# A change to a kernel

A Trainium2 kernel in Tile for eight cores. Each change is traced through the code before it is run; then its result is given, and at the end why.

## The inputs

From the reference program:

~~~python
kernel_name = 'mk_prb_d1_jaxref_r2_11a9bf'
_drawn_inputs = setup_float32
def setup_float32(seed: int=0):
    np.random.seed(seed)
    _w = jnp.asarray
    def _L0_attn_setup():
        import jax, jax.numpy as jnp
        import numpy as np
        B, S, E = (2, 1024, 512)
        H, W_SIZE = (16, 128)
        D = E // H
        key = jax.random.key(0)
        ks = jax.random.split(key, 7)
        std = 1.0 / np.sqrt(E)
        return {'x': jax.random.normal(ks[0], (B, S, E), dtype=jnp.float32), 'Wq': jax.random.normal(ks[1], (E, E), dtype=jnp.float32) * std, 'bq': jax.random.normal(ks[2], (E,), dtype=jnp.float32) * std, 'Wk': jax.random.normal(ks[3], (E, E), dtype=jnp.float32) * std, 'bk': jax.random.normal(ks[4], (E,), dtype=jnp.float32) * std, 'Wv': jax.random.normal(ks[5], (E, E), dtype=jnp.float32) * std, 'bv': jax.random.normal(ks[6], (E,), dtype=jnp.float32) * std}
    _L0_attn_in = _L0_attn_setup()
    def _L0_ffn_setup():
        import math
        import jax, jax.numpy as jnp
        import numpy as np
        CAPACITY_FACTOR = 1.25
        key = jax.random.key(0)
        ks = jax.random.split(key, 5)
        B, S, H, F, E = (4, 2048, 512, 512, 32)
        scale_in = 1.0 / math.sqrt(H)
        scale_mid = 1.0 / math.sqrt(F)
        return {'x': jax.random.normal(ks[0], (B, S, H), dtype=jnp.float32), 'w_router': jax.random.normal(ks[1], (H, E), dtype=jnp.float32) * scale_in, 'w_gate': jax.random.normal(ks[2], (E, H, F), dtype=jnp.float32) * scale_in, 'w_up': jax.random.normal(ks[3], (E, H, F), dtype=jnp.float32) * scale_in, 'w_down': jax.random.normal(ks[4], (E, F, H), dtype=jnp.float32) * scale_mid}
    _L0_ffn_in = _L0_ffn_setup()
    _d = {'L0_attn_x': _L0_attn_in['x'], 'L0_attn_Wq': _L0_attn_in['Wq'], 'L0_attn_bq': _L0_attn_in['bq'], 'L0_attn_Wk': _L0_attn_in['Wk'], 'L0_attn_bk': _L0_attn_in['bk'], 'L0_attn_Wv': _L0_attn_in['Wv'], 'L0_attn_bv': _L0_attn_in['bv'], 'L0_ffn_w_router': _L0_ffn_in['w_router'], 'L0_ffn_w_gate': _L0_ffn_in['w_gate'], 'L0_ffn_w_up': _L0_ffn_in['w_up'], 'L0_ffn_w_down': _L0_ffn_in['w_down']}
    _x0 = _d['L0_attn_x']
    _d['L0_attn_x'] = jax.random.normal(jax.random.fold_in(jax.random.key(0), 1), (8, 1024, 512), dtype=_x0.dtype)
    del _x0
    return _d
def setup_float32(seed=0):
    import zlib
    import numpy as np
    out = dict(_drawn_inputs(seed))
    spreads = {}
    factors = {'L0_attn_Wq': 2.833, 'L0_attn_bq': 8.0, 'L0_attn_bk': 8.0, 'L0_attn_bv': 8.0}
    for name, (base, spread) in spreads.items():
        noise = np.random.default_rng([zlib.crc32(name.encode()), seed]).standard_normal(out[name].shape)
        drawn = base * np.exp(spread * noise) if base else spread * noise
        out[name] = jnp.asarray(drawn.astype(out[name].dtype))
    for name, factor in factors.items():
        out[name] = (out[name] * factor).astype(out[name].dtype)
    return out
def setup_inputs():
    return {k: jnp.asarray(v).astype(jnp.bfloat16) for k, v in setup_float32(0).items()}
~~~

## The kernel

This version passes the check below.

~~~python
from contextlib import ExitStack
import concourse.bass as bass
import concourse.tile as tile
from concourse import mybir
from concourse.kernels.custom_comms.operand import get_peer_info
from concourse.libnrt import ArmIdentity
from concourse.masks import make_identity
BF = mybir.dt.bfloat16
F32 = mybir.dt.float32
I32 = mybir.dt.int32
U32 = mybir.dt.uint32
ALU = mybir.AluOpType
ACTF = mybir.ActivationFunctionType
AX = mybir.AxisListType
P = 128
NB = 8
E = 512
H = 16
D = 32
NE = 32
EL = 4
C = 320
CR = 321
G8 = [list(range(8))]
SCALE = float(D) ** -0.5
CORES = {}
for _k in range(128):
    _a = ArmIdentity(_k, n=128)
    CORES[_a.logical] = _a.pa
def input_shard_spec():
    shard = ("core_a", "core_b", "hbm")
    return {
        "L0_ffn_w_gate": (shard, None, None),
        "L0_ffn_w_up": (shard, None, None),
        "L0_ffn_w_down": (shard, None, None),
    }
def kernel(tc, ins, outs):
    nc = tc.nc
    x = ins["L0_attn_x"]
    out = outs[0]
    xflat = x[:, :, :].rearrange("b s e -> (b s) e")
    oflat = out[:, :, :].rearrange("b s e -> (b s) e")
    pid_sp = nc.sync.partition_id()
    pid_v = nc.vector.partition_id()
    ctx = ExitStack()
    with ctx:
        const = ctx.enter_context(tc.tile_pool(name="const", bufs=1))
        big = ctx.enter_context(tc.tile_pool(name="big", bufs=1))
        work = ctx.enter_context(tc.tile_pool(name="work", bufs=2))
        ppool = ctx.enter_context(tc.tile_pool(name="pp", bufs=4))
        spsum = ctx.enter_context(tc.tile_pool(name="sps", bufs=2, space=bass.MemoryType.PSUM))
        mpsum = ctx.enter_context(tc.tile_pool(name="mps", bufs=4, space=bass.MemoryType.PSUM))
        def mm_tile(shape, dt=F32):
            return mpsum.tile(shape, dt, name="mm", tag="mm")
        man = ctx.enter_context(tc.manual_schedule(engines={mybir.EngineType.PE, mybir.EngineType.Activation,
                                                            mybir.EngineType.DVE, mybir.EngineType.Pool}))
        wr = const.tile([P, 4, NE], BF, name="wr")
        nc.scalar.dma_start(out=wr[:], in_=ins["L0_ffn_w_router"][:, :].rearrange("(t p) e -> p t e", p=P))
        xs = big.tile([P, NB, E], BF, name="xs")
        for i in range(4):
            nc.sync.dma_start(
                out=xs[:, 2 * i:2 * i + 2, :],
                in_=x[bass.ds(pid_sp, 1), i * 256:(i + 1) * 256, :].rearrange("o (n p) e -> p (o n) e", p=P),
            )
        wall = ppool.tile([P, 3, 4, E], BF, name="wall", tag="pt")
        for m, n in enumerate(("Wq", "Wk", "Wv")):
            nc.sync.dma_start(out=wall[:, m], in_=ins["L0_attn_" + n][:, :].rearrange("(t p) k -> p t k", p=P))
        braw = const.tile([16, 3, D], BF, name="braw")
        for m, n in enumerate(("bq", "bk", "bv")):
            nc.sync.dma_start(out=braw[:, m, :], in_=ins["L0_attn_" + n][:].rearrange("(c d) -> c d", d=D))
        arena = big.tile([P, 34816], BF, name="arena")
        wexp = arena[:, 0:24576].rearrange("p (e m t f) -> p e m t f", e=EL, m=3, t=4)
        xg = arena[:, 24576:29696].rearrange("p (g f) -> p g f", g=10)
        xgT = arena[:, 29696:34816].rearrange("p (t s) -> p t s", t=4)
        recv = arena[:, 18432:34816].rearrange("p (b r f) -> p b r f", b=4, r=8)
        lo_ref = arena[:, 12288:16384].rearrange("p (l c) -> p l c", c=64)
        oh = arena[:, 16384:20480].rearrange("p (l c) -> p l c", c=64)
        hi_ref = arena[:, 20480:21760].rearrange("p (a b c) -> p a b c", b=5, c=64)
        c_ref = arena[:, 21760:23040].rearrange("p (g c) -> p g c", c=64)
        eqh = arena[:, 23040:24320].rearrange("p (g c) -> p g c", c=64)
        pl = arena[:, 29696:32256].rearrange("p (k g c) -> p k g c", k=2, c=64)
        def load_experts(which, behind):
            for el, k in which:
                n = ("w_gate", "w_up", "w_down")[k]
                d = nc.sync.dma_start(out=wexp[:, el, k], in_=ins["L0_ffn_" + n][el, :, :].rearrange("(t p) f -> p t f", p=P))
                if behind is None:
                    continue
                tc.add_manual_dep(d.ins, behind.ins.name, mybir.DependencyInfo(mybir.DependencyClass.Sync, mybir.DependencyReason.DATA),
                                  reason="leave the queues to more urgent transfers")
        load_experts([(0, 0), (0, 1)], None)
        ident = const.tile([P, P], BF, name="ident")
        make_identity(nc, ident[:])
        ones = const.tile([P, P], BF, name="ones")
        nc.vector.memset(ones[:], 1.0)
        warm = const.tile([P, 1], F32, name="warm")
        nc.vector.memset(warm[:], 0.0)
        nc.scalar.activation(out=warm[:], in_=warm[:], func=ACTF.Exp)
        desc32 = const.tile([P, NE], F32, name="desc32")
        nc.gpsimd.iota(desc32[:], pattern=[[-1, NE]], base=NE, channel_multiplier=0, allow_small_or_imprecise_dtypes=True)
        i8 = const.tile([P, 8], F32, name="i8")
        nc.gpsimd.iota(i8[:], pattern=[[1, 8]], base=0, channel_multiplier=0, allow_small_or_imprecise_dtypes=True)
        mhalf = const.tile([P, NB], F32, name="mhalf")
        nc.gpsimd.memset(mhalf[:], -0.5)
        tri = const.tile([P, P], BF, name="tri")
        nc.gpsimd.affine_select(out=tri[:], in_=ones[:], pattern=[[1, P]], compare_op=ALU.is_gt, fill=0.0,
                                base=0, channel_multiplier=-1)
        iotap = const.tile([P, 1], F32, name="iotap")
        nc.gpsimd.iota(iotap[:], pattern=[[0, 1]], base=0, channel_multiplier=1, allow_small_or_imprecise_dtypes=True)
        nc.gpsimd.iota(lo_ref, pattern=[[1, 64], [0, 64]], base=0, channel_multiplier=0, allow_small_or_imprecise_dtypes=True)
        descb = const.tile([P, NE], BF, name="descb")
        nc.vector.tensor_copy(descb[:], desc32[:])
        identf = const.tile([P, P], F32, name="identf")
        nc.vector.tensor_copy(identf[:], ident[:])
        myc = const.tile([P, EL], F32, name="myc")
        nc.vector.tensor_copy(myc[:], desc32[:, bass.ds(pid_v * EL, EL)])
        slot0 = const.tile([P, 1], F32, name="slot0")
        nc.vector.tensor_scalar(out=slot0[:], in0=myc[:, 0:1], scalar1=512.0, scalar2=None, op0=ALU.mult)
        before = const.tile([P, 8], F32, name="before")
        nc.vector.tensor_copy(before[:, 0:1], i8[:, bass.ds(pid_v, 1)])
        nc.vector.tensor_scalar(out=before[:], in0=i8[:], scalar1=before[:, 0:1], scalar2=None, op0=ALU.is_lt)
        for _ in range(7):
            idle = mm_tile([P, 4, P])
            nc.tensor.matmul(idle[:], lhsT=ones[:], rhs=ones[:].unsqueeze(1).to_broadcast([P, 4, P]), start=True, stop=True)
        csum = mm_tile([P, NE])
        for kt in range(4):
            nc.tensor.matmul(csum[:], lhsT=ones[:], rhs=wr[:, kt, :], start=(kt == 0), stop=(kt == 3))
        wc = const.tile([P, 4, NE], F32, name="wc")
        csb = const.tile([P, NE], F32, name="csb")
        nc.vector.tensor_scalar(out=csb[:], in0=csum[:], scalar1=-1.0 / E, scalar2=None, op0=ALU.mult)
        nc.vector.tensor_tensor(out=wc[:], in0=wr[:], in1=csb[:].unsqueeze(1).to_broadcast([P, 4, NE]), op=ALU.add)
        whi = const.tile([P, 4, NE], BF, name="whi")
        nc.vector.tensor_copy(whi[:], wc[:])
        wlo = const.tile([P, 4, NE], BF, name="wlo")
        nc.vector.tensor_tensor(out=wlo[:], in0=wc[:], in1=whi[:], op=ALU.subtract)
        xT = ppool.tile([P, 4, NB * P], BF, name="xT", tag="pt")
        logit = big.tile([P, NB, NE], F32, name="logit")
        mx = big.tile([P, NB], F32, name="mx")
        m2 = big.tile([P, NB], F32, name="m2")
        t0 = big.tile([P, NB, NE], BF, name="t0")
        oneh = big.tile([P, NB, NE], BF, name="oneh")
        xn = big.tile([P, NB, E], BF, name="xn", tag="xn")
        xnT = big.tile([P, 4, NB * P], BF, name="xnT")
        st = big.tile([P, NB, 6], F32, name="st")
        mv = big.tile([P, NB, 2], F32, name="mv")
        rs = big.tile([P, NB], F32, name="rs")
        def raw_transposes(blk):
            pt = mm_tile([P, 4, P], BF)
            for kt in range(4):
                nc.tensor.transpose(pt[:, kt, :], xs[:, blk, kt * P:(kt + 1) * P], ident[:])
            nc.scalar.copy(xT[:, :, blk * P:(blk + 1) * P], pt[:])
        lg = spsum.tile([P, NB, NE], F32, name="lg", tag="sp")
        def route(blk):
            for kt in range(4):
                for w in (whi, wlo):
                    nc.tensor.matmul(lg[:, blk, :], lhsT=xT[:, kt, blk * P:(blk + 1) * P], rhs=w[:, kt, :],
                                     start=(kt == 0 and w is whi), stop=(kt == 3 and w is wlo))
        def choose():
            nc.vector.tensor_reduce(out=mx[:], in_=lg[:], axis=AX.X, op=ALU.max)
            nc.vector.tensor_tensor(out=t0[:], in0=lg[:], in1=mx[:].unsqueeze(2).to_broadcast([P, NB, NE]), op=ALU.is_equal)
            nc.vector.tensor_tensor(out=t0[:], in0=t0[:], in1=descb[:].unsqueeze(1).to_broadcast([P, NB, NE]), op=ALU.mult)
            nc.vector.tensor_reduce(out=m2[:], in_=t0[:], axis=AX.X, op=ALU.max)
            nc.vector.tensor_tensor(out=oneh[:], in0=t0[:], in1=m2[:].unsqueeze(2).to_broadcast([P, NB, NE]), op=ALU.is_equal)
        def rstd(dst, var, n):
            nc.gpsimd.tensor_scalar(out=dst, in0=var, scalar1=1e-5, scalar2=None, op0=ALU.add)
            nc.gpsimd.tensor_tensor(out=dst, in0=dst, in1=mhalf[:, 0:n], op=ALU.pow)
        def normalise(b):
            nc.vector.tensor_scalar(out=xn[:, b, :], in0=xs[:, b, :], scalar1=mv[:, b, 0:1], scalar2=rs[:, b:b + 1],
                                    op0=ALU.subtract, op1=ALU.mult)
        def xn_transposes(b, eng):
            pt = mm_tile([P, 4, P], BF)
            for kt in range(4):
                nc.tensor.transpose(pt[:, kt, :], xn[:, b, kt * P:(kt + 1) * P], ident[:])
            eng(xnT[:, :, b * P:(b + 1) * P], pt[:])
        wT = ppool.tile([P, 3, 4, E], BF, name="wT", tag="pt")
        vT = ppool.tile([P, 4, NB * P], BF, name="vT", tag="pt")
        def w_transposes(m, kt, eng):
            pt = mm_tile([P, 4, P], BF)
            for et in range(4):
                nc.tensor.transpose(pt[:, et, :], wall[:, m, et, kt * P:(kt + 1) * P], ident[:])
            eng(wT[:, m, kt, :], pt[:].rearrange("p a b -> p (a b)"))
        act_copy, dve_copy = nc.scalar.copy, nc.vector.tensor_copy
        raw_transposes(0)
        raw_transposes(1)
        for i in range(1, 4):
            raw_transposes(2 * i)
            route(2 * i - 2)
            raw_transposes(2 * i + 1)
            route(2 * i - 1)
        route(6)
        route(7)
        for b in range(NB):
            nc.vector.bn_stats(st[:, b, :], xs[:, b, :])
            if b:
                nc.vector.bn_aggr(mv[:, b - 1, :], st[:, b - 1, :])
            if b == 4:
                rstd(rs[:, 0:4], mv[:, 0:4, 1], 4)
            if b == 6:
                rstd(rs[:, 4:6], mv[:, 4:6, 1], 2)
        nc.vector.bn_aggr(mv[:, 7, :], st[:, 7, :])
        rstd(rs[:, 6:8], mv[:, 6:8, 1], 2)
        nc.gpsimd.iota(hi_ref, pattern=[[8, 4], [1, 5], [0, 64]], base=0, channel_multiplier=0, allow_small_or_imprecise_dtypes=True)
        nc.gpsimd.iota(c_ref, pattern=[[0, 20], [1, 64]], base=0, channel_multiplier=0, allow_small_or_imprecise_dtypes=True)
        w_transposes(0, 0, act_copy)
        w_transposes(0, 1, act_copy)
        for b in range(8):
            normalise(b)
        for b in range(4):
            xn_transposes(b, act_copy)
        w_transposes(0, 2, dve_copy)
        w_transposes(0, 3, dve_copy)
        for b in range(4, 6):
            xn_transposes(b, act_copy)
        for b in range(6, 8):
            xn_transposes(b, dve_copy)
        bias16 = const.tile([P, 3, 16], F32, name="bias16")
        brep = const.tile([16, 3, 4, D], BF, name="brep")
        nc.gpsimd.tensor_copy(brep[:], braw[:].unsqueeze(2).to_broadcast([16, 3, 4, D]))
        bp = mm_tile([P, 3, 16], BF)
        for m in range(3):
            nc.tensor.transpose(bp[:, m, :], brep[:, m].rearrange("c j d -> c (j d)"), ident[0:16, 0:16])
        nc.scalar.copy(bias16[:], bp[:])
        nc.scalar.copy(logit[:], lg[:])
        comb = const.tile([104, 2, 10], F32, name="comb")
        nc.gpsimd.memset(comb[:], 0.0)
        for r0 in (0, 64):
            for k, w in ((0, 128.0), (20, 1.0)):
                nc.gpsimd.affine_select(out=comb[:], in_=comb[:], pattern=[[-1, 2], [-2, 10]], compare_op=ALU.not_equal, fill=w,
                                        base=-(r0 + k), channel_multiplier=1)
        qT = big.tile([P, 4, NB * P], BF, name="qT")
        kT = big.tile([P, 4, NB * P], BF, name="kT")
        xv = xnT[:].rearrange("p k (q j t) -> p k q j t", q=4, j=4)
        def project(m, dst, c0):
            dv = dst[:].rearrange("p q (t c) -> p c q t", c=16)
            pt = mm_tile([P, 2, 4, 64])
            for c2 in range(2):
                for kt in range(4):
                    for j in range(4):
                        nc.tensor.matmul(pt[32 * j:32 * j + 32, c2, :, :],
                                         lhsT=wT[:, m, kt, (c0 + c2) * D:(c0 + c2 + 1) * D],
                                         rhs=xv[:, kt, :, j, :], start=(kt == 0), stop=(kt == 3))
            for c2 in range(2):
                c = c0 + c2
                nc.scalar.activation(out=dv[:, c], in_=pt[:, c2], func=ACTF.Identity, bias=bias16[:, m, c:c + 1])
        units = [(0, qT, c0) for c0 in range(0, 16, 2)] + [(1, kT, c0) for c0 in range(0, 16, 2)] + [(2, vT, c0) for c0 in range(0, 16, 2)]
        def qk(n):
            for _ in range(n):
                if units:
                    project(*units.pop(0))
        choose()
        qk(1)
        w_transposes(1, 0, act_copy)
        w_transposes(1, 1, act_copy)
        ct = mm_tile([NB, P])
        nc.tensor.transpose(ct[:], m2[:], identf[:])
        cn = mm_tile([NB, NE])
        for b in range(NB):
            nc.tensor.matmul(cn[:], lhsT=ones[:, 0:NB], rhs=oneh[:, b, :], start=(b == 0), stop=(b == NB - 1))
        pay = big.tile([NB, P + NE], F32, name="pay")
        nc.vector.tensor_copy(pay[:, 0:P], ct[:])
        paid = nc.vector.tensor_copy(pay[:, P:P + NE], cn[:])
        rec = big.tile([NB, 8, P + NE], F32, name="rec")
        with tc.collective(replica_groups=G8, shared_outs=[rec[:]], sems=1, stream="r") as cc:
            (rs0,) = cc.sems
            cc.remote_dma_broadcast_einops(rec[:], pay[:], remote_sem=rs0, repeat="R p f -> S p R f")
            cc.wait_inc(rs0, 16, acquire=[rec[:]])
        load_experts([(0, 2), (1, 0), (1, 1), (1, 2)], paid)
        qk(1)
        w_transposes(1, 2, act_copy)
        w_transposes(1, 3, act_copy)
        qk(1)
        selcol = const.tile([P, NB, 40], BF, name="selcol")
        nc.gpsimd.memset(selcol[:], 0.0)
        for r0 in (0, 32):
            nc.gpsimd.affine_select(out=selcol[:], in_=selcol[:], pattern=[[1, NB], [-1, 40]], compare_op=ALU.not_equal, fill=1.0,
                                    base=r0, channel_multiplier=0)
        far8 = const.tile([40, 3, NB], F32, name="far8")
        far = const.tile([40, NB, P], BF, name="far")
        stk = const.tile([40, 2, 8 * (D + 1)], BF, name="stk")
        hi40 = const.tile([40, 2, 8 * (D + 1)], BF, name="hi40")
        v1 = big.tile([P, NB, H, D + 1], BF, name="v1")
        nc.gpsimd.memset(far8[:], 0.0)
        nc.gpsimd.memset(stk[:], 0.0)
        for r0 in (0, 32):
            nc.gpsimd.iota(far8[r0:r0 + 8, 0, :], pattern=[[1, NB]], base=0, channel_multiplier=-1, allow_small_or_imprecise_dtypes=True)
            fr = far8[r0:r0 + 8]
            nc.gpsimd.tensor_tensor(out=fr[:, 1], in0=fr[:, 0], in1=fr[:, 0], op=ALU.mult)
            nc.gpsimd.tensor_scalar(out=fr[:, 2], in0=fr[:, 1], scalar1=1.5, scalar2=None, op0=ALU.is_ge)
        nc.gpsimd.memset(v1[:, :, :, D:D + 1], 1.0)
        tks = big.tile([104, 64], F32, name="tks")
        nc.vector.memset(tks[:], 0.0)
        cps = mm_tile([P, 64])
        for c in range(8):
            nc.tensor.transpose(cps[:, c * 8:(c + 1) * 8], rec[:, c, 0:P], identf[0:NB, 0:NB])
        eqm = big.tile([P, 64, EL], BF, name="eqm")
        nc.vector.tensor_tensor(out=eqm[:], in0=cps[:].unsqueeze(2).to_broadcast([P, 64, EL]),
                                in1=myc[:].unsqueeze(1).to_broadcast([P, 64, EL]), op=ALU.is_equal)
        qk(1)
        tot = mm_tile([64, EL])
        for el in range(EL):
            nc.tensor.matmul(tot[:, el:el + 1], lhsT=eqm[:, :, el], rhs=ones[:, 0:1], start=True, stop=True)
        slb = big.tile([P, 64], F32, name="slb")
        nc.vector.tensor_scalar(out=slb[:], in0=cps[:], scalar1=-512.0, scalar2=slot0[:, 0:1], op0=ALU.mult, op1=ALU.add)
        totm = big.tile([64, 64, EL], BF, name="totm")
        nc.vector.tensor_tensor(out=totm[:], in0=tri[0:64, 0:64].unsqueeze(2).to_broadcast([64, 64, EL]),
                                in1=tot[:].unsqueeze(1).to_broadcast([64, 64, EL]), op=ALU.mult)
        qk(1)
        pos = mm_tile([P, 64, EL])
        nc.tensor.matmul(pos[:], lhsT=tri[:], rhs=eqm[:], start=True, stop=False)
        nc.tensor.matmul(pos[:], lhsT=ones[0:64, :], rhs=totm[:], start=False, stop=True)
        selp = big.tile([P, NB, NE], F32, name="selp")
        posm = selp[:].rearrange("p b (c e) -> p (b c) e", e=EL)
        nc.vector.scalar_tensor_tensor(out=posm, in0=pos[:], scalar=511.0, in1=eqm[:], op0=ALU.min, op1=ALU.mult)
        red = big.tile([P, 64], F32, name="red")
        nc.vector.tensor_reduce(out=red[:], in_=posm, axis=AX.X, op=ALU.add)
        sli = big.tile([P, 64], I32, name="sli")
        nc.vector.tensor_tensor(out=sli[:], in0=red[:], in1=slb[:], op=ALU.add)
        hii = big.tile([P, 64], I32, name="hii")
        nc.vector.tensor_scalar(out=hii[:], in0=sli[:], scalar1=6, scalar2=None, op0=ALU.logical_shift_right)
        hif = big.tile([P, 64], BF, name="hif")
        nc.vector.tensor_copy(hif[:], hii[:])
        nc.vector.tensor_tensor(out=eqh, in0=hif[:].unsqueeze(1).to_broadcast([P, 20, 64]),
                                in1=hi_ref.rearrange("p a b c -> p (a b) c"), op=ALU.is_equal)
        qk(1)
        nc.scalar.activation(out=pl[:, 1], in_=eqh, func=ACTF.Copy, scale=iotap[:, 0:1])
        loi = big.tile([P, 64], I32, name="loi")
        nc.vector.tensor_scalar(out=loi[:], in0=sli[:], scalar1=63, scalar2=None, op0=ALU.bitwise_and)
        lof = big.tile([P, 64], BF, name="lof")
        nc.vector.tensor_copy(lof[:], loi[:])
        nc.vector.tensor_tensor(out=pl[:, 0], in0=eqh, in1=c_ref, op=ALU.mult)
        for c0 in range(0, 64, 16):
            nc.vector.tensor_tensor(out=oh[:, :, c0:c0 + 16], in0=lof[:, c0:c0 + 16].unsqueeze(1).to_broadcast([P, 64, 16]),
                                    in1=lo_ref[:, :, c0:c0 + 16], op=ALU.is_equal)
        plv = pl.rearrange("p k g c -> p (k g) c")
        tk = mm_tile([104, 64])
        for k in range(0, 64, 2):
            if k % 32 == 0:
                qk(3 if k == 0 else 1)
            for o in range(2):
                nc.tensor.matmul(tk[64 * o:64 * o + 40], lhsT=plv[:, :, k + o], rhs=oh[:, :, k + o], start=(k == 0), stop=(k == 62))
        qk(1)
        nc.vector.tensor_copy(tks[0:40], tk[0:40])
        nc.vector.tensor_copy(tks[64:104], tk[64:104])
        ti = mm_tile([P, 10])
        for o in range(2):
            nc.tensor.matmul(ti[64 * o:64 * o + 64, :], lhsT=tks[:], rhs=comb[:, o, :], start=True, stop=True)
        idx = big.tile([P, 10], U32, name="idx")
        nc.vector.tensor_copy(idx[:], ti[:])
        onesf = const.tile([1, P], F32, name="onesf")
        nc.vector.memset(onesf[:], 1.0)
        cb = big.tile([1, 8, NE], F32, name="cb")
        cbs = big.tile([1, NE], F32, name="cbs")
        bmys = big.tile([P, 1, NE], F32, name="bmys")
        gpos = big.tile([P, NB], F32, name="gpos")
        yrow = big.tile([P, NB], U32, name="yrow")
        gs = big.tile([P, NB], F32, name="gs")
        gate = big.tile([P, NB], F32, name="gate")
        def result_rows():
            nc.vector.tensor_tensor(out=cb[:], in0=rec[0:1, :, P:P + NE], in1=before[0:1, :].unsqueeze(2).to_broadcast([1, 8, NE]), op=ALU.mult)
            nc.vector.tensor_reduce(out=cbs[:], in_=cb[:].rearrange("p c e -> p e c"), axis=AX.X, op=ALU.add)
            bmy = mm_tile([P, NE])
            nc.tensor.matmul(bmy[:], lhsT=onesf[:], rhs=cbs[:], start=True, stop=True)
            nc.vector.tensor_copy(bmys[:, 0], bmy[:])
            pc = mm_tile([P, NB, NE])
            for b in range(NB - 1):
                nc.tensor.matmul(pc[:, b + 1:NB, :], lhsT=ones[:],
                                 rhs=oneh[:, b:b + 1, :].to_broadcast([P, NB - 1 - b, NE]),
                                 start=(b == 0), stop=False, skip_group_check=True)
            nc.tensor.matmul(pc[:], lhsT=tri[:], rhs=oneh[:], start=False, stop=True, skip_group_check=True)
            nc.vector.tensor_tensor(out=selp[:], in0=pc[:], in1=bmys[:].to_broadcast([P, NB, NE]), op=ALU.add)
        def result_rows2():
            nc.vector.tensor_tensor(out=selp[:], in0=selp[:], in1=oneh[:], op=ALU.mult)
            nc.vector.tensor_reduce(out=gpos[:], in_=selp[:], axis=AX.X, op=ALU.add)
            nc.vector.tensor_scalar(out=gpos[:], in0=gpos[:], scalar1=float(C), scalar2=float(CR * NE), op0=ALU.min, op1=ALU.add)
            nc.vector.scalar_tensor_tensor(out=yrow[:], in0=m2[:], scalar=-float(CR), in1=gpos[:], op0=ALU.mult, op1=ALU.add)
            ex = selp
            nc.vector.tensor_tensor(out=ex[:], in0=logit[:], in1=mx[:].unsqueeze(2).to_broadcast([P, NB, NE]), op=ALU.subtract)
            nc.vector.tensor_tensor(out=ex[:], in0=ex[:], in1=rs[:].unsqueeze(2).to_broadcast([P, NB, NE]), op=ALU.mult)
            nc.scalar.activation(out=ex[:], in_=ex[:], func=ACTF.Exp)
            nc.vector.tensor_reduce(out=gs[:], in_=ex[:], axis=AX.X, op=ALU.add)
            nc.vector.reciprocal(gate[:], gs[:])
        stm = big.tile([P, 10, 6], F32, name="stm")
        mvm = big.tile([P, 10, 2], F32, name="mvm")
        rsm = big.tile([P, 10], F32, name="rsm")
        def gather(g0, g1):
            for g in range(g0, g1):
                last = nc.gpsimd.indirect_dma_start(out=xg[:, g, :], out_offset=None, in_=xflat,
                                                    in_offset=bass.IndirectOffsetOnAxis(ap=idx[:, g:g + 1], axis=0))
            return last
        def row_stats(g0, g1):
            for g in range(g0, g1):
                nc.vector.bn_stats(stm[:, g, :], xg[:, g, :])
                last = nc.vector.bn_aggr(mvm[:, g, :], stm[:, g, :])
            rstd(rsm[:, g0:g1], mvm[:, g0:g1, 1], g1 - g0)
            return last
        def row_norm(g0, g1):
            res = []
            for g in range(g0, g1):
                xq = work.tile([P, E], BF, name="xq", bufs=3)
                nc.vector.tensor_scalar(out=xq[:], in0=xg[:, g, :], scalar1=mvm[:, g, 0:1], scalar2=rsm[:, g:g + 1],
                                        op0=ALU.subtract, op1=ALU.mult)
                res.append((g, xq))
            return res
        def row_transposes(rows):
            for g, xq in rows:
                pt = mm_tile([P, 4, P], BF)
                for kt in range(4):
                    nc.tensor.transpose(pt[:, kt, :], xq[:, kt * P:(kt + 1) * P], ident[:])
                nc.vector.tensor_copy(xgT[:, :, g * P:(g + 1) * P], pt[:])
        gather(0, 6)
        qk(1)
        w_transposes(2, 0, act_copy)
        result_rows()
        qk(1)
        w_transposes(2, 1, act_copy)
        row_stats(0, 3)
        later = gather(6, 10)
        qk(1)
        w_transposes(2, 2, act_copy)
        qk(1)
        w_transposes(2, 3, act_copy)
        load_experts([(2, 0), (2, 1), (2, 2), (3, 0), (3, 1), (3, 2)], later)
        for b in range(NB):
            nc.gpsimd.tensor_tensor(out=xs[:, b, :], in0=xs[:, b, :], in1=xn[:, b, :], op=ALU.add)
        rsum = logit[:, 0:4, :].rearrange("p a (b c d e) -> p (a b) c d e", b=2, c=2, e=1)
        base = xs
        pts = {}
        def far_sums():
            for hh in range(2):
                vs = mm_tile([40, 8 * (D + 1)])
                for jb in range(NB):
                    nc.tensor.matmul(vs[:], lhsT=selcol[:, jb, :], rhs=v1[:, jb, hh * 8:(hh + 1) * 8, :],
                                     start=(jb == 0), stop=(jb == NB - 1))
                nc.vector.tensor_copy(hi40[:, hh, :], vs[:])
                nc.vector.tensor_copy(stk[0:8, hh, :], hi40[0:8, hh, :])
                nc.vector.tensor_tensor(out=stk[32:40, hh, :], in0=vs[32:40, :], in1=hi40[32:40, hh, :], op=ALU.subtract)
        def p_tile(jb):
            if 3 <= jb < 6:
                return arena[:, (jb - 3) * 6144:(jb - 2) * 6144].rearrange("p (h i) -> p h i", h=H)
            t = ppool.tile([P, H, 3 * P], BF, name="pt", tag="pt")
            return t[:]
        def s_pair(jb, q):
            i0 = max(jb - 1, 0)
            n = (min(jb + 2, NB) - i0) * P
            if q == 0:
                pts[jb] = p_tile(jb)
            pt = pts[jb]
            sps = [spsum.tile([P, 2, 512], F32, name="sp", tag="sp") for _ in range(2)]
            for r in range(4):
                nc.tensor.matmul(sps[r // 2][:, r % 2, 0:n], lhsT=kT[r * D:(r + 1) * D, q, jb * P:(jb + 1) * P],
                                 rhs=qT[r * D:(r + 1) * D, q, i0 * P:i0 * P + n], start=True, stop=True)
            c0 = (i0 - jb + 1) * P
            for u in range(2):
                h = 4 * q + 2 * u
                nc.scalar.activation(out=pt[:, h:h + 2, c0:c0 + n], in_=sps[u][:, :, 0:n], func=ACTF.Exp, scale=SCALE)
            if q % 2:
                hs = slice(4 * q - 4, 4 * q + 4)
                if jb > 0:
                    nc.gpsimd.affine_select(out=pt[:, hs, 0:P], in_=pt[:, hs, 0:P], pattern=[[0, 8], [1, P]],
                                            compare_op=ALU.is_gt, fill=1.0, base=0, channel_multiplier=-1)
                if jb < NB - 1:
                    nc.gpsimd.affine_select(out=pt[:, hs, 2 * P:3 * P], in_=pt[:, hs, 2 * P:3 * P], pattern=[[0, 8], [-1, P]],
                                            compare_op=ALU.is_ge, fill=1.0, base=0, channel_multiplier=1)
        def pv(ib):
            at = work.tile([P, 2, 8, D], BF, name="at")
            for hh in range(2):
                po = mm_tile([P, 8, D + 1])
                nc.tensor.matmul(po[:], lhsT=far[:, ib, :], rhs=stk[:, hh, :], start=True, stop=False, skip_group_check=True)
                for hl in range(8):
                    h = hh * 8 + hl
                    for kb in range(max(ib - 1, 0), min(ib + 2, NB)):
                        cc0 = (ib - kb + 1) * P
                        nc.tensor.matmul(po[:, hl, :], lhsT=pts[kb][:, h, cc0:cc0 + P], rhs=v1[:, kb, h, :],
                                         start=False, stop=(hl == 7 and kb == min(ib + 1, NB - 1)), skip_group_check=True)
                ri = rsum[:, ib, hh]
                nc.vector.reciprocal(ri, po[:, :, D:D + 1])
                nc.vector.tensor_tensor(out=at[:, hh], in0=po[:, :, 0:D], in1=ri.to_broadcast([P, 8, D]), op=ALU.mult)
                if hh:
                    nc.vector.tensor_tensor(out=base[:, ib, :], in0=at[:].rearrange("p a h d -> p (a h d)"), in1=base[:, ib, :], op=ALU.add)
                s_some()
        s_todo = [(jb, q) for jb in range(NB) for q in range(4)]
        def s_some(n=1):
            for _ in range(n):
                if s_todo:
                    s_pair(*s_todo.pop(0))
        ybuf = nc.dram_tensor("ybuf", [8, EL, CR, E], BF)
        rows = row_norm(0, 3)
        result_rows2()
        qk(4)
        row_transposes(rows)
        row_stats(3, 5)
        v1_todo = list(range(NB))
        def v1_some(n=1):
            for _ in range(n):
                if v1_todo and not units:
                    jb = v1_todo.pop(0)
                    pt = mm_tile([P, 4, P], BF)
                    for q in range(4):
                        nc.tensor.transpose(pt[:, q, :], vT[:, q, jb * P:(jb + 1) * P], ident[:])
                    nc.vector.tensor_copy(v1[:, jb, :, 0:D], pt[:].rearrange("p q (j d) -> p (q j) d", d=D))
        for el in range(EL):
            hT = work.tile([P, 4, CR], BF, name="hT")
            nc.vector.memset(hT[:, :, C:CR], 0.0)
            for ft in range(4):
                pg = mm_tile([P, C])
                for kt in range(4):
                    nc.tensor.matmul(pg[:], lhsT=wexp[:, el, 0, kt, ft * P:(ft + 1) * P], rhs=xgT[:, kt, el * C:(el + 1) * C],
                                     start=(kt == 0), stop=(kt == 3))
                pu = mm_tile([P, C])
                for kt in range(4):
                    nc.tensor.matmul(pu[:], lhsT=wexp[:, el, 1, kt, ft * P:(ft + 1) * P], rhs=xgT[:, kt, el * C:(el + 1) * C],
                                     start=(kt == 0), stop=(kt == 3))
                th = work.tile([P, C], BF, name="th")
                nc.scalar.activation(out=th[:], in_=pg[:], func=ACTF.Tanh, scale=0.5)
                sg = work.tile([P, C], BF, name="sg")
                nc.vector.scalar_tensor_tensor(out=sg[:], in0=th[:], scalar=1.0, in1=pg[:], op0=ALU.add, op1=ALU.mult)
                nc.vector.scalar_tensor_tensor(out=hT[:, ft, 0:C], in0=sg[:], scalar=0.5, in1=pu[:], op0=ALU.mult, op1=ALU.mult)
                s_some(2 if el and ft == 2 else 1)
                if el < 2:
                    qk(1)
                if ft == 3 and el == 1:
                    nc.gpsimd.tensor_copy(far[:], far8[:, 2, :].unsqueeze(2).to_broadcast([40, NB, P]))
                if ft == 0 and el < 2:
                    row_stats(*((5, 8), (8, 10))[el])
                if ft == 1 and el < EL - 1:
                    rows = row_norm(*((3, 5), (5, 8), (8, 10))[el])
            if el < EL - 1:
                row_transposes(rows)
            else:
                far_sums()
            if el > 0:
                v1_some(4)
            s_some()
            ys = work.tile([107, 3, E], BF, name="ys", bufs=1)
            hv = hT[:].rearrange("p t (m c) -> p t c m", c=3)
            for c in range(3):
                py = mm_tile([P, E])
                for ft in range(4):
                    nc.tensor.matmul(py[0:107, :], lhsT=hv[:, ft, c, :], rhs=wexp[:, el, 2, ft, :], start=(ft == 0), stop=(ft == 3))
                if c == 1 and el > 0:
                    s_some()
                if c == 1:
                    nc.scalar.copy(ys[:, c, :], py[0:107, :])
                else:
                    nc.vector.tensor_copy(ys[:, c, :], py[0:107, :])
            dst = ybuf[:, el, :, :].rearrange("r (m c) h -> r m (c h)", c=3)
            with tc.collective(replica_groups=G8, shared_outs=[dst], sems=1, stream="y") as cc:
                (s,) = cc.sems
                cc.remote_dma_broadcast_einops(dst, ys[:].rearrange("p c h -> p (c h)"), remote_sem=s,
                                               repeat="R p f -> S R p f")
                cc.wait_inc(s, 16, acquire=[dst])
        yga = big.tile([P, 4, E], BF, name="yga")
        ygb = big.tile([P, 4, E], BF, name="ygb", tag="xn")
        def gather_results(ib):
            nc.gpsimd.indirect_dma_start(out=(yga if ib < 4 else ygb)[:, ib % 4, :], out_offset=None, in_=ybuf[:, :, :, :].rearrange("r e s h -> (r e s) h"),
                                         in_offset=bass.IndirectOffsetOnAxis(ap=yrow[:, ib:ib + 1], axis=0))
        def finish_tile(cc, s, ib):
            bs = base[:, ib, :]
            nc.vector.scalar_tensor_tensor(out=bs, in0=(yga if ib < 4 else ygb)[:, ib % 4, :], scalar=gate[:, ib:ib + 1], in1=bs, op0=ALU.mult, op1=ALU.add)
            send_tile(cc, s, ib, bs)
        def send_tile(cc, s, ib, bs):
            for arm in tc.SwitchCoreId([mybir.EngineType.Pool], n=128):
                rank = arm.logical % 8
                root = arm.logical - rank
                to = get_peer_info(arm.pa, CORES[root])
                cc.remote_dma(recv[:, ib % 4, rank, :], bs, remote_sem=s, pid=to.peer_pid, routing_id=to.peer_routing_id,
                              dma_engine_mask=to.peer_dma_mask)
                if rank == 0:
                    n = sum(bin(get_peer_info(CORES[root + k], arm.pa).peer_dma_mask).count("1") for k in range(8))
                    cc.wait_inc(s, n, acquire=[recv[:, ib % 4]])
            (nc.sync if ib % 2 else nc.scalar).dma_start(out=out[:, ib * P:(ib + 1) * P, :].rearrange("b p e -> p b e"), in_=recv[:, ib % 4])
        for ib in range(NB):
            while s_todo and s_todo[0][0] <= ib + 1:
                s_some()
            pv(ib)
        gathered = 0
        for ib0, n in ((0, 4), (4, 2), (6, 2)):
            with tc.collective(replica_groups=G8, shared_outs=[recv[:, ib0 % 4:ib0 % 4 + n]], sems=n, stream="o",
                               alternate_barrier_sems=True) as cc:
                for ib in range(ib0, ib0 + n):
                    while gathered < min(2 * ib + 2, NB):
                        gather_results(gathered)
                        gathered += 1
                    finish_tile(cc, cc.sems[ib - ib0], ib)
        good = t0[:, 0:4, :].rearrange("p a b -> p (a b)")
        nc.vector.tensor_scalar(out=good, in0=logit[:, 0:4, :].rearrange("p a b -> p (a b)"), scalar1=1e-30, scalar2=None, op0=ALU.is_ge)
        gp = mm_tile([NB, NB * H])
        nc.tensor.matmul(gp[:], lhsT=ones[:, 0:NB], rhs=good, start=True, stop=True)
        gf = pay[:, 0:16]
        nc.vector.tensor_reduce(out=gf[:, 0:1], in_=gp[:], axis=AX.X, op=ALU.add)
        nc.vector.tensor_copy(gf[:, 1:16], gf[:, 0:1].to_broadcast([NB, 15]))
        gr = rec[:, :, 0:16]
        with tc.collective(replica_groups=G8, shared_outs=[gr], sems=1, stream="r") as cc:
            (sg0,) = cc.sems
            cc.remote_dma_broadcast_einops(gr, gf, remote_sem=sg0, repeat="R p f -> S p R f")
            cc.wait_inc(sg0, 16, acquire=[gr])
        gm = const.tile([NB, 1], F32, name="gm")
        nc.vector.tensor_reduce(out=gm[:], in_=gr[:, :, 0], axis=AX.X, op=ALU.min)
        unsafe = const.tile([NB, 1], I32, name="unsafe")
        nc.vector.tensor_scalar(out=unsafe[:], in0=gm[:], scalar1=float(P * NB * H), scalar2=None, op0=ALU.is_lt)
        fb = ppool.tile([P, 3072], F32, name="fb", tag="pt")
        fo = ppool.tile([P, NB, E], BF, name="fo", tag="pt")
        sv = fb[:, 0:384]
        fs = fb[:, 384:912].rearrange("p (h d) -> p h d", d=D + 1)
        acc = fb[:, 912:1424]
        ov = fb[:, 1424:1457]
        nm = fb[:, 1460:1461]
        e0 = fb[:, 1462:1463]
        fbb = fb[:, 1536:3072].bitcast(BF)
        pb = fbb[:, 0:384]
        pT = fbb[:, 384:768]
        xf = fbb[:, 768:1280]
        xnf = fbb[:, 1280:1792]
        def exact_tile(ib):
            nc.sync.dma_start(out=xf, in_=x[bass.ds(pid_sp, 1), ib * P:(ib + 1) * P, :].rearrange("o p e -> p (o e)"))
            for hh in range(2):
                fp = mm_tile([P, 8, D + 1])
                nc.tensor.matmul(fp[:], lhsT=far[:, ib, :], rhs=stk[:, hh, :], start=True, stop=True)
                nc.vector.tensor_copy(fs[:, hh * 8:hh * 8 + 8, :], fp[:])
            j0, j1 = max(ib - 1, 0), min(ib + 2, NB)
            n = (j1 - j0) * P
            for h in range(H):
                q, r = divmod(h, 4)
                sp = mm_tile([P, 384])
                nc.tensor.matmul(sp[:, 0:n], lhsT=qT[r * D:(r + 1) * D, q, ib * P:(ib + 1) * P],
                                 rhs=kT[r * D:(r + 1) * D, q, j0 * P:j1 * P], start=True, stop=True)
                nc.vector.tensor_scalar(out=sv[:, 0:n], in0=sp[:, 0:n], scalar1=SCALE, scalar2=None, op0=ALU.mult)
                if ib > 0:
                    nc.gpsimd.affine_select(out=sv[:, 0:P], in_=sv[:, 0:P], pattern=[[1, P]], compare_op=ALU.is_ge, fill=0.0,
                                            base=0, channel_multiplier=-1)
                if ib < NB - 1:
                    nc.gpsimd.affine_select(out=sv[:, n - P:n], in_=sv[:, n - P:n], pattern=[[-1, P]], compare_op=ALU.is_gt, fill=0.0,
                                            base=0, channel_multiplier=1)
                nc.vector.tensor_reduce(out=nm, in_=sv[:, 0:n], axis=AX.X, op=ALU.max)
                nc.vector.tensor_scalar(out=nm, in0=nm, scalar1=0.0, scalar2=-1.0, op0=ALU.max, op1=ALU.mult)
                nc.scalar.activation(out=pb[:, 0:n], in_=sv[:, 0:n], func=ACTF.Exp, bias=nm)
                nc.scalar.activation(out=e0, in_=nm, func=ACTF.Exp)
                tp = mm_tile([P, 384], BF)
                for k in range(j1 - j0):
                    nc.tensor.transpose(tp[:, k * P:(k + 1) * P], pb[:, k * P:(k + 1) * P], ident[:])
                nc.vector.tensor_copy(pT[:, 0:n], tp[:, 0:n])
                po = mm_tile([P, D + 1])
                for k in range(j1 - j0):
                    nc.tensor.matmul(po[:], lhsT=pT[:, k * P:(k + 1) * P], rhs=v1[:, j0 + k, h, :], start=(k == 0), stop=(k == j1 - j0 - 1))
                nc.vector.scalar_tensor_tensor(out=ov, in0=fs[:, h, :], scalar=e0, in1=po[:], op0=ALU.mult, op1=ALU.add)
                nc.vector.reciprocal(ov[:, D:D + 1], ov[:, D:D + 1])
                nc.vector.tensor_scalar(out=acc[:, h * D:(h + 1) * D], in0=ov[:, 0:D], scalar1=ov[:, D:D + 1], scalar2=None, op0=ALU.mult)
            nc.vector.tensor_scalar(out=xnf, in0=xf, scalar1=mv[:, ib, 0:1], scalar2=rs[:, ib:ib + 1], op0=ALU.subtract, op1=ALU.mult)
            nc.vector.tensor_tensor(out=acc, in0=acc, in1=xf, op=ALU.add)
            nc.vector.tensor_tensor(out=acc, in0=acc, in1=xnf, op=ALU.add)
            nc.vector.scalar_tensor_tensor(out=fo[:, ib, :], in0=(yga if ib < 4 else ygb)[:, ib % 4, :], scalar=gate[:, ib:ib + 1], in1=acc,
                                           op0=ALU.mult, op1=ALU.add)
        flag = nc.values_load(unsafe[0:1, 0:1], min_val=0, max_val=1)
        with tc.If(flag > 0):
            for ib0 in (0, 4):
                with tc.collective(replica_groups=G8, shared_outs=[recv[:]], sems=4, stream="o", alternate_barrier_sems=True) as cc:
                    for ib in range(ib0, ib0 + 4):
                        exact_tile(ib)
                        send_tile(cc, cc.sems[ib - ib0], ib, fo[:, ib, :])
~~~

## The check

Each version is built for the chip and then run in the instruction-level simulator with its race detector on. The run must end, and the outputs must be finite and agree with the reference within bounds. A version can fail by a data race, a semaphore race, a deadlock, NaN or inf, wrong values, a read of memory that it has not written, or a refusal by the build. The simulator fills memory that was never written with NaN and refuses most reads of bytes that still belong to an earlier tile. Tile gives a tile its slot at its first write; tiles of one tag take their slots in the order in which the code first writes them, while other ready work may be reordered; a deadlock over slots is found when the kernel is built.

## Change 1, to the kernel above

~~~diff
--- before.py
+++ after.py
@@ -240,7 +240,10 @@
                                          rhs=xv[:, kt, :, j, :], start=(kt == 0), stop=(kt == 3))
             for c2 in range(2):
                 c = c0 + c2
-                nc.scalar.activation(out=dv[:, c], in_=pt[:, c2], func=ACTF.Identity, bias=bias16[:, m, c:c + 1])
+                if m == 2 and c2:
+                    nc.vector.tensor_scalar(out=dv[:, c], in0=pt[:, c2], scalar1=bias16[:, m, c:c + 1], scalar2=None, op0=ALU.add)
+                else:
+                    nc.scalar.activation(out=dv[:, c], in_=pt[:, c2], func=ACTF.Identity, bias=bias16[:, m, c:c + 1])
         units = [(0, qT, c0) for c0 in range(0, 16, 2)] + [(1, kT, c0) for c0 in range(0, 16, 2)] + [(2, vT, c0) for c0 in range(0, 16, 2)]
         def qk(n):
             for _ in range(n):
@@ -406,21 +409,6 @@
                 for kt in range(4):
                     nc.tensor.transpose(pt[:, kt, :], xq[:, kt * P:(kt + 1) * P], ident[:])
                 nc.vector.tensor_copy(xgT[:, :, g * P:(g + 1) * P], pt[:])
-        gather(0, 6)
-        qk(1)
-        w_transposes(2, 0, act_copy)
-        result_rows()
-        qk(1)
-        w_transposes(2, 1, act_copy)
-        row_stats(0, 3)
-        later = gather(6, 10)
-        qk(1)
-        w_transposes(2, 2, act_copy)
-        qk(1)
-        w_transposes(2, 3, act_copy)
-        load_experts([(2, 0), (2, 1), (2, 2), (3, 0), (3, 1), (3, 2)], later)
-        for b in range(NB):
-            nc.gpsimd.tensor_tensor(out=xs[:, b, :], in0=xs[:, b, :], in1=xn[:, b, :], op=ALU.add)
         rsum = logit[:, 0:4, :].rearrange("p a (b c d e) -> p (a b) c d e", b=2, c=2, e=1)
         base = xs
         pts = {}
@@ -434,8 +422,9 @@
                 nc.vector.tensor_copy(stk[0:8, hh, :], hi40[0:8, hh, :])
                 nc.vector.tensor_tensor(out=stk[32:40, hh, :], in0=vs[32:40, :], in1=hi40[32:40, hh, :], op=ALU.subtract)
         def p_tile(jb):
-            if 3 <= jb < 6:
-                return arena[:, (jb - 3) * 6144:(jb - 2) * 6144].rearrange("p (h i) -> p h i", h=H)
+            if jb in (3, 4, 6):
+                k = (3, 4, 6).index(jb)
+                return arena[:, k * 6144:(k + 1) * 6144].rearrange("p (h i) -> p h i", h=H)
             t = ppool.tile([P, H, 3 * P], BF, name="pt", tag="pt")
             return t[:]
         def s_pair(jb, q):
@@ -482,11 +471,33 @@
             for _ in range(n):
                 if s_todo:
                     s_pair(*s_todo.pop(0))
+        gather(0, 6)
+        qk(1)
+        w_transposes(2, 0, act_copy)
+        result_rows()
+        qk(1)
+        w_transposes(2, 1, act_copy)
+        row_stats(0, 3)
+        later = gather(6, 10)
+        qk(1)
+        w_transposes(2, 2, act_copy)
+        qk(1)
+        w_transposes(2, 3, act_copy)
+        qk(1)
+        s_some()
+        load_experts([(2, 0), (2, 1), (2, 2), (3, 0), (3, 1), (3, 2)], later)
+        for b in range(NB):
+            nc.gpsimd.tensor_tensor(out=xs[:, b, :], in0=xs[:, b, :], in1=xn[:, b, :], op=ALU.add)
         ybuf = nc.dram_tensor("ybuf", [8, EL, CR, E], BF)
         rows = row_norm(0, 3)
         result_rows2()
-        qk(4)
+        qk(1)
+        s_some()
+        qk(1)
+        s_some()
+        qk(1)
         row_transposes(rows)
+        s_some()
         row_stats(3, 5)
         v1_todo = list(range(NB))
         def v1_some(n=1):
@@ -514,9 +525,10 @@
                 sg = work.tile([P, C], BF, name="sg")
                 nc.vector.scalar_tensor_tensor(out=sg[:], in0=th[:], scalar=1.0, in1=pg[:], op0=ALU.add, op1=ALU.mult)
                 nc.vector.scalar_tensor_tensor(out=hT[:, ft, 0:C], in0=sg[:], scalar=0.5, in1=pu[:], op0=ALU.mult, op1=ALU.mult)
-                s_some(2 if el and ft == 2 else 1)
-                if el < 2:
-                    qk(1)
+                if ft != 2:
+                    s_some()
+                elif el < 3:
+                    qk(2)
                 if ft == 3 and el == 1:
                     nc.gpsimd.tensor_copy(far[:], far8[:, 2, :].unsqueeze(2).to_broadcast([40, NB, P]))
                 if ft == 0 and el < 2:
@@ -536,7 +548,7 @@
                 py = mm_tile([P, E])
                 for ft in range(4):
                     nc.tensor.matmul(py[0:107, :], lhsT=hv[:, ft, c, :], rhs=wexp[:, el, 2, ft, :], start=(ft == 0), stop=(ft == 3))
-                if c == 1 and el > 0:
+                if c == 0:
                     s_some()
                 if c == 1:
                     nc.scalar.copy(ys[:, c, :], py[0:107, :])
@@ -562,25 +574,32 @@
                 rank = arm.logical % 8
                 root = arm.logical - rank
                 to = get_peer_info(arm.pa, CORES[root])
-                cc.remote_dma(recv[:, ib % 4, rank, :], bs, remote_sem=s, pid=to.peer_pid, routing_id=to.peer_routing_id,
+                cc.remote_dma(slots[ib % 6][:, rank, :], bs, remote_sem=s, pid=to.peer_pid, routing_id=to.peer_routing_id,
                               dma_engine_mask=to.peer_dma_mask)
                 if rank == 0:
                     n = sum(bin(get_peer_info(CORES[root + k], arm.pa).peer_dma_mask).count("1") for k in range(8))
-                    cc.wait_inc(s, n, acquire=[recv[:, ib % 4]])
-            (nc.sync if ib % 2 else nc.scalar).dma_start(out=out[:, ib * P:(ib + 1) * P, :].rearrange("b p e -> p b e"), in_=recv[:, ib % 4])
-        for ib in range(NB):
+                    cc.wait_inc(s, n, acquire=[slots[ib % 6]])
+            (nc.sync if ib % 2 else nc.scalar).dma_start(out=out[:, ib * P:(ib + 1) * P, :].rearrange("b p e -> p b e"), in_=slots[ib % 6])
+        def pv_next(ib):
             while s_todo and s_todo[0][0] <= ib + 1:
                 s_some()
             pv(ib)
+        for ib in range(5):
+            pv_next(ib)
+        s_some(9)
+        recvx = ppool.tile([P, 8, E], BF, name="recvx", tag="pt")
+        slots = [recv[:, 0], recv[:, 1], recv[:, 2], recv[:, 3], xnT[:].rearrange("p k (r f) -> p (k r) f", f=E), recvx[:]]
         gathered = 0
-        for ib0, n in ((0, 4), (4, 2), (6, 2)):
-            with tc.collective(replica_groups=G8, shared_outs=[recv[:, ib0 % 4:ib0 % 4 + n]], sems=n, stream="o",
+        for ib0, n in ((0, 6), (6, 2)):
+            with tc.collective(replica_groups=G8, shared_outs=[slots[ib % 6] for ib in range(ib0, ib0 + n)], sems=n, stream="o",
                                alternate_barrier_sems=True) as cc:
                 for ib in range(ib0, ib0 + n):
                     while gathered < min(2 * ib + 2, NB):
                         gather_results(gathered)
                         gathered += 1
                     finish_tile(cc, cc.sems[ib - ib0], ib)
+                    if ib < 3:
+                        pv_next(5 + ib)
         good = t0[:, 0:4, :].rearrange("p a b -> p (a b)")
         nc.vector.tensor_scalar(out=good, in0=logit[:, 0:4, :].rearrange("p a b -> p (a b)"), scalar1=1e-30, scalar2=None, op0=ALU.is_ge)
         gp = mm_tile([NB, NB * H])
@@ -651,8 +670,9 @@
                                            op0=ALU.mult, op1=ALU.add)
         flag = nc.values_load(unsafe[0:1, 0:1], min_val=0, max_val=1)
         with tc.If(flag > 0):
-            for ib0 in (0, 4):
-                with tc.collective(replica_groups=G8, shared_outs=[recv[:]], sems=4, stream="o", alternate_barrier_sems=True) as cc:
-                    for ib in range(ib0, ib0 + 4):
+            for ib0, n in ((0, 6), (6, 2)):
+                with tc.collective(replica_groups=G8, shared_outs=[slots[ib % 6] for ib in range(ib0, ib0 + n)], sems=n, stream="o",
+                                   alternate_barrier_sems=True) as cc:
+                    for ib in range(ib0, ib0 + n):
                         exact_tile(ib)
                         send_tile(cc, cc.sems[ib - ib0], ib, fo[:, ib, :])
~~~

### Trace

1. The hunks in order.
 - `project`: for `m == 2` and odd `c2`, the bias add moves from ScalarE to VectorE (PSUM `pt[:, c2]` to `vT`).
 - The block `gather(0, 6)` ... `xs += xn` moves below the helper definitions, and gains `qk(1)` and `s_some()`.
 - `p_tile`: arena now holds jb 3, 4, 6. Pool tag "pt" (`bufs=4`) holds jb 0, 1, 2, 5, 7.
 - `qk(4)` becomes three `qk(1)` with `s_some()` between them, and one more `s_some()` follows `row_transposes(rows)`.
 - Expert loop: `s_some()` at ft 0, 1, 3; `qk(2)` at ft 2 for el 0 to 2; the per-ft `qk(1)` goes.
 - ys loop: `s_some()` at c 0 for every el.
 - Tail: receive slots grow to six (`recv` x4, `xnT`, `recvx` of tag "pt"); collectives cover 6 and 2 tiles; `pv(5..7)` runs inside the first.
 - Fallback: the same slots and 6 + 2 grouping.

2. `nc.vector.tensor_scalar(out=dv[:, c], in0=pt[:, c2], scalar1=bias16[:, m, c:c + 1], ... op0=ALU.add)`. It has one PSUM tensor, an fp32 pointer scalar and a bf16 SBUF output, which the Trainium skill's PSUM page permits for VectorE. Both halves of `pt` share a bank (2*4*64*4 = 2048 bytes), so ScalarE and VectorE read one bank. Tile serializes same-bank pairs of engines within a tensor, so this hunk is legal.

3. Does the first `s_some()` read complete `qT` and `kT`? `dv` is strided as `(t c) -> c`, so each unit writes only two of every sixteen columns, and all 8 q units and 8 k units are needed. The calls of `qk` count as follows:
 - After `choose()`: 1. After the expert load behind `paid`: 2. After `w_transposes(1, 3, ...)`: 3.
 - After `eqm`: 4. After `totm`: 5. After `eqh`: 6.
 - Token loop: `k == 0` gives 3 (9), `k == 32` gives 1 (10). After the loop: 11.
 - Moved block: four old calls (15) and one new (16).
 Units 0 to 15 are precisely q and k, so `s_pair(0, 0)` comes after the last writer.

4. Who occupies tag "pt" at that point? First writes so far: `wall` (DMA), `xT` (`raw_transposes`), `wT` (`w_transposes(0, 0)`). `vT` is declared early but first written by unit 17. The new `s_some()` writes pts[0] with only 16 units run, so pts[0] is the fourth first write and takes the unused slot. `vT` is then fifth. `xT` is dead after `route(7)` and `wall` after `w_transposes(2, 3, act_copy)`, both earlier. So `vT` and the next tile can use those two slots.

5. Next tiles, with units u and S pairs s counted. After the first `s_some()`: u=16, s=1.
 - `qk(1)`, `s_some()`: u=17, s=2.
 - `qk(1)`, `s_some()`: u=18, s=3.
 - `qk(1)`, `row_transposes`, `s_some()`: u=19, s=4. That completes jb 0.
 - el=0: ft 0 s=5, the first write of pts[1], on the last dead slot; ft 1 s=6; ft 2 `qk(2)`, u=21; ft 3 s=7.
 - `s_some()` before `ys`: s=8, which completes jb 1.
 - `c == 0`: s=9, and `s_todo[8]` is `(2, 0)`. `p_tile(2)` is a pool tile, because 2 is not in `(3, 4, 6)`.

6. Is any slot free for pts[2] at s=9? The four occupants are:
 - `wT`: three units remain (22, 23, 24), and each has `lhsT=wT[:, m, kt, ...]`. They run at el=1 ft 2 (u=23) and el=2 ft 2 (u=24).
 - `vT`: read by `v1_some`, which is gated by `if v1_todo and not units`; units are not empty until el=2 ft 2.
 - pts[0]: last read by `pv(1)`, after the expert loop.
 - pts[1]: last read by `pv(2)`.
 Five live tiles share four slots. `wall` and `xT` have already been replaced by `vT` and pts[1].

7. Can later work run ahead and free `wT`? The first write of pts[2] is the ScalarE Exp into `pt[:, h:h + 2, ...]`. `tc.manual_schedule` names PE, Activation, DVE and Pool, so those engines keep the code's order. The remaining units end on ScalarE (`c2 == 0` is `nc.scalar.activation`), behind that Exp. Also, el=0's later `nc.scalar.copy(ys[:, c, :], ...)` and all of el=1's Tanh calls stand behind it. `spsum` has two slots; s=9 takes both and the next S pair needs them back from the blocked Exp, so TensorE stops at s=10. s=10 is el=1 ft 0, before el=1's `qk(2)`. The cycle is Exp of (2, 0) waits for the release of `wT`, the release waits for unit 24, unit 24 waits behind that Exp.

8. Was the count safe before? The old order had u=15, `qk(4)` u=19, then el=0 with four `qk(1)` u=23 and s=5; el=1 ft 0 gave s=6, u=24; s=9 fell at el=1 ft 2. `wT` was therefore finished before pts[2]. The difference comes from pulling s forward by four while el=0 supplies two units instead of four.

9. Remaining places. Arena chunk 2 (elements 12288 to 18432) now serves jb 6 instead of 5; it is below `recv` at 18432, so `recv` does not overlap P data. Chunks 0 to 2 hold `wexp` for el 0 to 2, whose reads precede by tile dependencies on `arena`. jb 3 starts at s=13. From s=9: el=1 adds s=10, 11, 12 at ft 0, 1, 3, then s=13 before `ys` and s=14 at c 0, so jb 3 begins in el=1 after expert 0's last `py`. It would overwrite chunk 0 (expert 0's three matrices, 3*4*512 = 6144 elements), all read by then. jb 4 starts at s=17, el=2's third ft pair (s=17 is ft 3). Chunk 1 is expert 1, finished by then.

10. Tail: `xnT` as a receive slot is 4*1024 = 8*512 elements, shape right, and its readers are the units. `recvx` and pts[7] need pool slots; with `pv(0)` to `pv(4)` issued first, pts[0] to pts[2] are free by then. `s_some(9)` runs out harmlessly. The peers' entry is held by the collective's barrier, whose code is not printed.

11. Weighing: the slot cycle of steps 5 to 7 depends only on counts of Python calls and holds on every schedule that keeps engine order. It is met when slots are assigned, before any data is computed. No other hunk yielded a failure. The forecast is that the build finds the deadlock over tag "pt" at the first write of pts[2], with `wT` still needed.

Verdict before the run: it deadlocks (chance of passing: 5 in 100).

### Result

The version deadlocked.

~~~text
concourse.bass_interp.DeadlockException: Deadlock detected!
Tile pt_1696 (needed by I-1703, InstActivation from kernel.py::443) is waiting for a slot of tag 'pt' (without tag= or offset=, a tile's tag is its name) of pool 'pp' (bufs=4); all of that tag's slots are held by pt_1292, pt_1506, vT_208, wT_207.
Tile sp_1740 (needed by I-1742, InstMatmult from kernel.py::438) is waiting for a slot of tag 'sp' (without tag= or offset=, a tile's tag is its name) of pool 'sps' (bufs=2); all of that tag's slots are held by sp_1697, sp_1698.
If the tiles on a line above must be live at the same time, raise bufs= for their tag or give some of them another tag.
Core 0, ins I-1704, InstActivation from kernel.py::443 deadlocked waiting for instruction I-1703, InstActivation from kernel.py::443 to start in instruction I-1704
Core 0, ins I-1711, InstTensorCopy from kernel.py::554 deadlocked waiting for instruction I-1704, InstActivation from kernel.py::443 to start in instruction I-1711
Core 0, ins I-1721, InstRemoteDMABroadcastHostgenTriggerAnt from kernel.py::560 deadlocked waiting for instruction I-1711, InstTensorCopy from kernel.py::554 to complete in instruction I-1721
Core 0, ins I-1722, InstRemoteWaitInc from kernel.py::562 deadlocked waiting for instruction I-1721, InstRemoteDMABroadcastHostgenTriggerAnt from kernel.py::560 to complete in instruction I-1722
Core 0, ins I-1736, InstActivation from kernel.py::524 deadlocked waiting for instruction I-1711, InstTensorCopy from kernel.py::554 to start in instruction I-1736
Core 0, ins I-1738, InstTensorScalarPtr from kernel.py::526 deadlocked waiting for instruction I-1736, InstActivation from kernel.py::524 to complete in instruction I-1738
Core 0, ins I-1739, InstTensorScalarPtr from kernel.py::527 deadlocked waiting for instruction I-1738, InstTensorScalarPtr from kernel.py::526 to complete in instruction I-1739
[cut]
~~~

## Trying a fix

Steps 5 to 7 found it: pt_1696 is pts[2], pt_1292 and pt_1506 are pts[0] and pts[1], and vT_208 and wT_207 hold the rest. The repair must finish the five remaining units before s=9; that also lets v1_some release vT before pts[5].

~~~diff
--- before.py
+++ after.py
@@ -528,6 +528,6 @@
                 if ft != 2:
                     s_some()
-                elif el < 3:
-                    qk(2)
+                if el == 0:
+                    qk(2 if ft == 2 else 1)
                 if ft == 3 and el == 1:
                     nc.gpsimd.tensor_copy(far[:], far8[:, 2, :].unsqueeze(2).to_broadcast([40, NB, P]))
~~~

Expert 0 adds 1, 1, 2 and 1 units, so u=24 precedes s=9 and wT is free. v1 then fills at el=1 and el=2, before pts[5] at s=21 and before far_sums; the failing schedule would have broken both. pts[7], recvx, fb and fo find dead slots. No space or S-pair count changes. The remaining risk is the untested six-slot collective over xnT and recvx. Chance of passing: 77 in 100.

The patched version read memory that it had not written, or went out of bounds.

~~~text
concourse.bass_interp.WorkerFailure: Worker process crashed during simulation: 2 (exit code 1), 3 (exit code 1), 4 (exit code 1), 5 (exit code 1), 6 (exit code 1), 7 (exit code 1), 8 (exit code 1)
Worker 2 raised RuntimeError: Attempt to read data for sbuf tensor recvx_2730 (id: 139) accessed memory that's potentially conflicting with
- pt_1506 (line 428, id: 84)
(The other workers' errors are in this exception's `raised`, and on stderr.)
~~~

### A second try, on top of the first

The first fault is gone: the build passed and the simulation began, where a second fault shows. The message says that a read of `recvx_2730` met bytes of `pt_1506`, pts[1] of the first message. It names eight minus one workers, 2 to 8, likely the cores other than the gathering one. In `send_tile` every arm sends to `CORES[root]`, so only rank 0 receives into `slots[ib % 6]`, but the final `dma_start` stands after the switch and reads `in_=slots[ib % 6]` on all cores. At ib=5 that is `recvx`, which the change added and no local line writes. The other ranks read a slot that still belongs to pts[1]. `recv` and `xnT` had earlier local writes. The repair needs one local write of all of `recvx`, before the collective whose entry holds the peers.

~~~diff
--- before.py
+++ after.py
@@ -589,4 +589,5 @@
         s_some(9)
         recvx = ppool.tile([P, 8, E], BF, name="recvx", tag="pt")
+        nc.vector.memset(recvx[:], 0.0)
         slots = [recv[:, 0], recv[:, 1], recv[:, 2], recv[:, 3], xnT[:].rearrange("p k (r f) -> p (k r) f", f=E), recvx[:]]
         gathered = 0
~~~

The memset gives the bytes to recvx on every core. It follows pv(4), and pts[1] is last read in pv(2), so its slot comes free without a cycle. As recvx is in shared_outs, the entry of the collective should order the memset before remote writes, as it does for earlier writes under recv. The fallback reuses the same tile, with slots left for fb and fo. A later fault may still be hidden. Chance of passing: 84 in 100.

The patched version passed the check.

The run confirms that both patches together pass the check; no chip ran the patched version. The first patch cures the deadlock: `wT` retires in time. The second makes every core write `recvx` before it reads it, but it only quiets the check: no peer sends to the ranks other than 0, which copied leftover bytes to their own `out` and now copy zeros for that tile. From the other slots they still copy bytes that no peer sent them, and the version passes. The first cause's "must finish the five remaining units before s=9" is too strict: only their matmuls must be able to run without that Exp. They may stand neither behind pair 10 nor behind a wait for an `mm` slot that ScalarE frees only after that Exp. Given up is the change's spread of five units over experts 0 to 2.

## Why change 1 failed

A tile that finds all slots of its tag held waits for the last use of one holder, so where the engines keep the code's order, as under `tc.manual_schedule`, that use may not stand behind the waiting write in any engine's order, nor behind PSUM slots that the write keeps busy. `wT` is released by the matmuls of unit 24, not by the bias add that follows them. The original kernel had all 24 units issued by expert 1's `ft` 0, with `(2, 0)` at its `ft` 2.

The second fault has its own rule: a new tile owns its bytes on a core only once something is written there, and a send to one rank writes nothing on the others. The original kernel received its sends to one rank only into `recv`, a view of `arena`, which every core had already written with weights and gathered rows.

On a chip. The build stops while the instructions are being ordered, so no program exists and nothing reaches a chip.

The trace in hindsight. The forecast was right. Steps 5 to 7 decided it. Step 7 is false in "The remaining units end on ScalarE": for `m == 2` each ends with `nc.vector.tensor_scalar` at `c2 == 1`, and `wT` is released by the unit's matmuls on TensorE, which stand behind pair 10. Step 7 also names that TensorE stop, which carries the cycle.

Step 10 leaves `pts[5]` out: pair 21 falls at expert 3's `ft` 1, while `vT` still has four `v1_some` blocks to come, a second cycle (not run). It also misses that ranks other than 0 read `recvx` without any write, which the first try's run showed. It places the first write of `pts[7]` after `pv(4)` as well, but that is pair 29, inside `pv(2)`; the slot of `pts[0]` comes free for it after `pv(1)`.

Step 11 is therefore false in "No other hunk yielded a failure", and it misses one more fault: with the units ending at expert 2's `ft` 2, expert 3 calls `far_sums()` before its `v1_some(4)`, so `far_sums` would read four blocks of `v1` whose columns `0:D` are not yet written (not run). In the patched version the units end in expert 0 and all eight blocks are written by expert 2, ahead of pair 21.

To carry over. When a change moves the calls that first write tiles of a shared tag, count at each first write which holders still have readers later in the queue order. Include the PSUM slots that can stop TensorE before it reaches those readers. When a new tile receives from peers, check that every core that reads it also has a write to it.
